# Tail of the last sequence: idle matmuls that keep the TensorEngine busy, a new interleaving of the feed-forward halves, and finer waits in the token mix

A Trainium2 kernel in raw Bass, reviewed for correctness before it was run.

## The reference

~~~python
import numpy as np
import jax
import jax.numpy as jnp
def _softmax(x, axis=-1):
    return jax.nn.softmax(x, axis=axis)
def _gelu(x):
    return jax.nn.gelu(x, approximate=True)
def _silu(x):
    return jax.nn.silu(x)
def _sigmoid(x):
    return jax.nn.sigmoid(x)
def _layernorm(x, axis=-1, eps=1e-05):
    m = jnp.mean(x, axis=axis, keepdims=True)
    v = jnp.var(x, axis=axis, keepdims=True)
    return (x - m) / jnp.sqrt(v + eps)
def _scatter_add(tgt, idx, src, axis=0):
    return tgt.at[idx].add(src)
def _segment_sum(src, seg, n):
    return jax.ops.segment_sum(src, seg, n)
kernel_name = 'mk_seq_postln_d1_jaxref_r8_047b36'
def setup_inputs(seed: int=0):
    np.random.seed(seed)
    _w = jnp.asarray
    def _L0_attn_setup():
        import jax, jax.numpy as jnp
        import numpy as np
        B, T, C = (4, 256, 128)
        NH = 16
        HS = C // NH
        key = jax.random.key(seed)
        k1, k2, k3, k4, k5 = jax.random.split(key, 5)
        s_in = 1.0 / np.sqrt(C)
        x = jax.random.normal(k1, (B, T, C), dtype=jnp.float32)
        w_attn = jax.random.normal(k2, (C, 3 * C), dtype=jnp.float32) * s_in
        b_attn = jnp.zeros((3 * C,), dtype=jnp.float32)
        w_proj = jax.random.normal(k3, (C, C), dtype=jnp.float32) * s_in
        b_proj = jnp.zeros((C,), dtype=jnp.float32)
        return {'x': x, 'w_attn': w_attn, 'b_attn': b_attn, 'w_proj': w_proj, 'b_proj': b_proj}
    _L0_attn_in = _L0_attn_setup()
    def _L0_ffn_setup():
        import jax, jax.numpy as jnp
        import numpy as np
        DIM = 128
        def _reference_tuple_inner(x, W_r, W_k, W_v, mu_r, mu_k):
            B, T, C = x.shape
            x_prev = jnp.concatenate([jnp.zeros((B, 1, C), x.dtype), x[:, :-1, :]], axis=1)
            xr = mu_r * x + (1.0 - mu_r) * x_prev
            xk = mu_k * x + (1.0 - mu_k) * x_prev
            r = jax.nn.sigmoid(jnp.einsum('btc,dc->btd', xr, W_r))
            k = jnp.einsum('btc,dc->btd', xk, W_k)
            k_act = jnp.square(jax.nn.relu(k))
            out = r * jnp.einsum('btc,dc->btd', k_act, W_v)
            new_state = x[:, -1, :]
            return (out, new_state)
        key = jax.random.key(seed)
        ks = jax.random.split(key, 6)
        B, T, C = (8, 256, DIM)
        x = jax.random.normal(ks[0], (B, T, C), dtype=jnp.float32)
        s = 1.0 / np.sqrt(C)
        W_r = jax.random.uniform(ks[1], (C, C), jnp.float32, -s, s)
        W_k = jax.random.uniform(ks[2], (C, C), jnp.float32, -s, s)
        W_v = jax.random.uniform(ks[3], (C, C), jnp.float32, -s, s)
        mu_r = jax.random.uniform(ks[4], (C,), jnp.float32)
        mu_k = jax.random.uniform(ks[5], (C,), jnp.float32)
        return {'x': x, 'W_r': W_r, 'W_k': W_k, 'W_v': W_v, 'mu_r': mu_r, 'mu_k': mu_k}
    _L0_ffn_in = _L0_ffn_setup()
    _d = {'L0_attn_x': _L0_attn_in['x'], 'L0_attn_w_attn': _L0_attn_in['w_attn'], 'L0_attn_b_attn': _L0_attn_in['b_attn'], 'L0_attn_w_proj': _L0_attn_in['w_proj'], 'L0_attn_b_proj': _L0_attn_in['b_proj'], 'L0_ffn_W_r': _L0_ffn_in['W_r'], 'L0_ffn_W_k': _L0_ffn_in['W_k'], 'L0_ffn_W_v': _L0_ffn_in['W_v'], 'L0_ffn_mu_r': _L0_ffn_in['mu_r'], 'L0_ffn_mu_k': _L0_ffn_in['mu_k']}
    _x0 = _d['L0_attn_x']
    _d['L0_attn_x'] = jax.random.normal(jax.random.fold_in(jax.random.key(seed), 1), (8, 512, 128), dtype=_x0.dtype)
    del _x0
    return _d
def reference(L0_attn_x, L0_attn_w_attn, L0_attn_b_attn, L0_attn_w_proj, L0_attn_b_proj, L0_ffn_W_r, L0_ffn_W_k, L0_ffn_W_v, L0_ffn_mu_r, L0_ffn_mu_k):
    def _L0_attn_ref(x, w_attn, b_attn, w_proj, b_proj):
        import jax, jax.numpy as jnp
        import numpy as np
        B, T, C = (4, 256, 128)
        NH = 16
        HS = C // NH
        Bsz, Tlen, Cdim = x.shape
        qkv = x @ w_attn + b_attn
        q, k, v = jnp.split(qkv, 3, axis=2)
        def heads(t):
            return t.reshape(Bsz, Tlen, NH, HS).transpose(0, 2, 1, 3)
        q, k, v = (heads(q), heads(k), heads(v))
        scale = 1.0 / np.sqrt(HS).astype(np.float32)
        att = jnp.einsum('bhqd,bhkd->bhqk', q, k) * scale
        causal = jnp.tril(jnp.ones((Tlen, Tlen), dtype=bool))
        att = jnp.where(causal, att, -jnp.inf)
        att = jax.nn.softmax(att, axis=-1)
        y = jnp.einsum('bhqk,bhkd->bhqd', att, v)
        y = y.transpose(0, 2, 1, 3).reshape(Bsz, Tlen, Cdim)
        return y @ w_proj + b_proj
    def _L0_ffn_ref(x, W_r, W_k, W_v, mu_r, mu_k):
        import jax, jax.numpy as jnp
        import numpy as np
        DIM = 128
        def _reference_tuple_inner(x, W_r, W_k, W_v, mu_r, mu_k):
            B, T, C = x.shape
            x_prev = jnp.concatenate([jnp.zeros((B, 1, C), x.dtype), x[:, :-1, :]], axis=1)
            xr = mu_r * x + (1.0 - mu_r) * x_prev
            xk = mu_k * x + (1.0 - mu_k) * x_prev
            r = jax.nn.sigmoid(jnp.einsum('btc,dc->btd', xr, W_r))
            k = jnp.einsum('btc,dc->btd', xk, W_k)
            k_act = jnp.square(jax.nn.relu(k))
            out = r * jnp.einsum('btc,dc->btd', k_act, W_v)
            new_state = x[:, -1, :]
            return (out, new_state)
        return _reference_tuple_inner(x, W_r, W_k, W_v, mu_r, mu_k)[0]
    x = L0_attn_x
    x = _layernorm(x + _L0_attn_ref(x, L0_attn_w_attn, L0_attn_b_attn, L0_attn_w_proj, L0_attn_b_proj), axis=-1)
    x = _layernorm(x + _L0_ffn_ref(x, L0_ffn_W_r, L0_ffn_W_k, L0_ffn_W_v, L0_ffn_mu_r, L0_ffn_mu_k), axis=-1)
    return x
_drawn_inputs = setup_inputs
def setup_inputs(seed=0):
    import zlib
    import numpy as np
    out = dict(_drawn_inputs(seed))
    spreads = {'L0_attn_b_attn': (0.0, 0.1), 'L0_attn_b_proj': (0.0, 0.1)}
    factors = {'L0_ffn_W_r': 3.02, 'L0_ffn_mu_r': 6.064}
    for name, (base, spread) in spreads.items():
        noise = np.random.default_rng([zlib.crc32(name.encode()), seed]).standard_normal(out[name].shape)
        drawn = base * np.exp(spread * noise) if base else spread * noise
        out[name] = jnp.asarray(drawn.astype(out[name].dtype))
    for name, factor in factors.items():
        out[name] = (out[name] * factor).astype(out[name].dtype)
    return out
~~~

## The kernel before

This version passed the check below.

Parts that the change does not touch are left out, as marked.

~~~python
from contextlib import ExitStack
import concourse.bass as bass
from concourse import mybir
F32 = mybir.dt.float32
BF16 = mybir.dt.bfloat16
U32 = mybir.dt.uint32
ALU = mybir.AluOpType
ACT = mybir.ActivationFunctionType
P = 128
NB, T, C = 8, 512, 128
NH = 16
HD = C // NH
NT = T // P
HG = 4
SLOTS = NH // HG
SCALE = float(HD) ** -0.5
EPS = 1e-5
LOWEST = -3.4e38
MASKED = -1e30
Q_PARTS = (0, 0, 0, 1, 1, 2)
K_PARTS = (0, 1, 2, 0, 1, 0)
BANDS = 8
MAX_BAND, MAX_STEP = len(Q_PARTS), 32
PAIRS = SLOTS // 2
SIDES = 2
STACKED = NH // SIDES
VW = 32
PCOL = (0, 512, 1024, 896)
PW = 1280
# ... lines 30 to 33 left out
EX_FILLS = fills((0,), (1, 3), 2, 0)
MX_FILLS = fills((3,), (2, 0), 1, 1)
EX_UNITS, MX_UNITS = len(EX_FILLS), len(MX_FILLS)
ZERO_AFTER = ((0, 4), (1, 8), (3, 8), (2, 10))
PV_ORDER = [t for t, _ in ZERO_AFTER]
STEPS = MX_UNITS
GROUPS = NB * SLOTS
UNITS = GROUPS * STEPS
PER_SEQ = SLOTS * STEPS
LEAD = 18
PV_AT = {1: 0, 3: 1, 6: 2, 8: 3}
ROW_DMAS = P // 32
PE_AT = {"xT": 0, "q": 2, "k": 9, "v": 12, "proj": 16, "x1T": 27, "kT": 33, "r": 37, "kv": 39}
ACT_AT = {"xT": 0, "q": 2, "q_full": 6, "k": 9, "k_full": 9, "q_mid": 10, "v": 12, "k_mid": 14, "norm2": 7, "norm2b": 13, "norm1": 23, "norm1b": 25, "share0": 27, "share1": 29, "share2": 30, "share3": 30, "kT": 34,
          "r": 36}
DVE_AT = {"aggregates2": 3, "rows1": 8, "rden1": 10, "ynT": 13, "add1": 16, "stats1": 18, "stats1b": 18, "aggregates1": 18, "rows0": 28, "rden0": 31, "gated": 39, "stats2": 2}
POOL_AT = {"deviations2": 2, "q_rest": 4, "k_rest": 9, "q_low": 11, "yn1": 8, "k_low": 13, "residual": 36, "deviations1": 21, "mix1": 29, "mix0": 30, "yn0": 30, "squares": 35, "add2": 38}
SP_AT = {"q_high": 6, "k_high": 9, "q_mid": 11, "q_low": 12, "k_mid": 14, "k_low": 14, "store": 15, "x_res": 2, "x_in": 20}
MX_BANKS, EX_BANKS = 3, 3
def head_of(g, h):
    return h * SLOTS + g
def side_of(g, h):
    s, p = divmod(h, HG // 2)
    return slice(s * P // SIDES, (s + 1) * P // SIDES), g * (HG // 2) + p
def place(unit):
    return unit // PER_SEQ, unit // STEPS, unit % STEPS
SHARED_ORDER = sorted(PE_AT, key=PE_AT.get)
HEAD_ORDER = "xT q k v wT bp".split()
def shared_uses():
    n, at = 0, {}
    for name in HEAD_ORDER:
        n += 1
        at[-1, name] = n
    for b in range(NB):
        for name in SHARED_ORDER:
            prev_missing = b == 0 and name in ("proj", "x1T", "kT", "r", "kv")
            next_missing = b == NB - 1 and name in ("xT", "q", "k", "v")
            if not (prev_missing or next_missing):
                n += 1
                at[b, name] = n
    return at
SHARED_USES = shared_uses()
def wait(eng, sem, value):
    if value > 0:
        eng.wait_ge(sem, value)
def block_kernel(nc, x, w_attn, b_attn, w_proj, b_proj, W_r, W_k, W_v, mu_r, mu_k, out):
    with ExitStack() as ctx:
        def sb(name, shape, dt=F32):
            return ctx.enter_context(nc.sbuf_tensor(name, shape, dt))
        def sem(name):
            return ctx.enter_context(nc.semaphore(name))
        ident = sb("ident", [P, P])
        mask_wide = sb("mask_wide", [P, T])
        neg_one = sb("neg_one", [2 * NH, T], BF16)
        zero_b = sb("zero_b", [2 * NH, T], BF16)
        w_in = sb("w_in", [P, 3 * C])
        w_q = sb("w_q", [P, C])
        w_k = sb("w_k", [P, C])
        w_o = sb("w_o", [P, C])
        w_ffn = sb("w_ffn", [P, 3, C])
        w_ffnT = sb("w_ffnT", [P, 3, C])
        b_q = sb("b_q", [P, 1])
        b_k = sb("b_k", [P, 1])
        b_v = sb("b_v", [P, 1])
        b_v_wide = sb("b_v_wide", [P, P])
        b_o = sb("b_o", [P, C])
        b_out = sb("b_out", [P, C])
        mu = [sb(f"mu{i}", [P, 1]) for i in range(2)]
        mu_rest = [sb(f"mu_rest{i}", [P, 1]) for i in range(2)]
        exponent = sb("exponent", [P, NT])
        x_in = [sb(f"x_in{i}", [P, NT, C]) for i in range(2)]
        x_res = [sb(f"x_res{i}", [P, NT, C]) for i in range(2)]
        xT = sb("xT", [P, T])
        q_part = sb("q_part", [P, 3, T], BF16)
        k_part = sb("k_part", [P, 3, T], BF16)
        q_full = sb("q_full", [P, T])
        k_full = sb("k_full", [P, T])
        q_rest = sb("q_rest", [P, T])
        k_rest = sb("k_rest", [P, T])
        q_st = [sb(f"q_st{i}", [P, STACKED, T], BF16) for i in range(2)]
        k_st = [sb(f"k_st{i}", [P, STACKED, T], BF16) for i in range(2)]
        vals = [sb(f"vals{i}", [P, NT, NH, VW]) for i in range(2)]
        yn = sb("yn", [P, T // 32, 2, 2, HD])
        ynT = sb("ynT", [P, T])
        h1 = sb("h1", [P, NT, C])
        x1 = sb("x1", [P, NT, C])
        mix_cur = [sb(f"mix_cur{i}", [P, T]) for i in range(2)]
        mix_prev = [sb(f"mix_prev{i}", [P, T]) for i in range(2)]
        mixT = [sb(f"mixT{i}", [P, T]) for i in range(2)]
        gate = sb("gate", [P, NT, C])
        relu = sb("relu", [P, T])
        kact = sb("kact", [P, T])
        gated = sb("gated", [P, NT, C])
        h2 = sb("h2", [P, NT, C])
        o_sb = sb("o_sb", [P, NT, C])
        stats = [sb(f"stats{i}", [P, NT, 6]) for i in range(2)]
        mv = [sb(f"mv{i}", [P, NT, 2]) for i in range(2)]
        var_eps = [sb(f"var_eps{i}", [P, NT]) for i in range(2)]
        rstd = [sb(f"rstd{i}", [P, NT]) for i in range(2)]
        neg_mean = [sb(f"neg_mean{i}", [P, NT]) for i in range(2)]
        shift = [sb(f"shift{i}", [P, NT]) for i in range(2)]
        m_max = [sb(f"m_max{i}", [P, HG, NT]) for i in range(2)]
        masked = [sb(f"masked{i}", [P, T]) for i in range(6)]
        m_part = sb("m_part", [P, SIDES, 2, HG // 2 * NT], BF16)
        m_turn = [sb(f"m_turn{i}", [P, 32], BF16) for i in range(2)]
        probs = [sb(f"probs{i}", [P, HG, PW]) for i in range(2)]
        y_rows = sb("y_rows", [P, T // 32, VW])
        rden = sb("rden", [P, T // 32, 2])
        def bank_of(name):
            return ctx.enter_context(nc.psum_tensor(name, [P, T], F32))
        mx_ps = [bank_of(f"mx_ps{i}") for i in range(MX_BANKS)]
        ex_ps = [bank_of(f"ex_ps{i}") for i in range(EX_BANKS)]
        pv_ps = bank_of("pv_ps")
        sh_ps = bank_of("sh_ps")
        w_in_loaded, w_loaded = sem("w_in_loaded"), sem("w_loaded")
        b_q_loaded, b_k_loaded, vecs_loaded = sem("b_q_loaded"), sem("b_k_loaded"), sem("vecs_loaded")
        xin_loaded = [sem(f"xin_loaded{i}") for i in range(2)]
        xres_loaded = [sem(f"xres_loaded{i}") for i in range(2)]
        ident_ready, row_consts = sem("ident_ready"), sem("row_consts")
        q_zeroed, k_zeroed = sem("q_zeroed"), sem("k_zeroed")
        vals_ready, small_consts = sem("vals_ready"), sem("small_consts")
        mask_ready = sem("mask_ready")
        w_qk_ready, b_v_ready, mu_ready = sem("w_qk_ready"), sem("b_v_ready"), sem("mu_ready")
        ones_stacked = [sem(f"ones_stacked{i}") for i in range(2)]
        q_stacked, k_stacked = sem("q_stacked"), sem("k_stacked")
        rows_stacked = sem("rows_stacked")
        mx_full, mx_read = sem("mx_full"), sem("mx_read")
        ex_full, exp_done = sem("ex_full"), sem("exp_done")
        m_hi, m_lo, m_turned = sem("m_hi"), sem("m_lo"), sem("m_turned")
        causal = sem("causal")
        pv_done, rows_done, rden_done = sem("pv_done"), sem("rows_done"), sem("rden_done")
        yn_done, ynT_done = sem("yn_done"), sem("ynT_done")
        sh_full, sh_read = sem("sh_full"), sem("sh_read")
        high = [sem("q_high"), sem("k_high")]
        rest_done = [sem("q_rest_done"), sem("k_rest_done")]
        mid = [sem("q_mid"), sem("k_mid")]
        low = [sem("q_low"), sem("k_low")]
        xres_ready = sem("xres_ready")
        bn = [sem("bn1"), sem("bn2")]
        mean_var = [sem("mean_var1"), sem("mean_var2")]
        var_ready = [sem("var_ready1"), sem("var_ready2")]
        rstd_ready = [sem("rstd_ready1"), sem("rstd_ready2")]
        neg_mean_ready = [sem("neg_mean_ready1"), sem("neg_mean_ready2")]
        shift_ready = [sem("shift_ready1"), sem("shift_ready2")]
        x1_done, o_done, h2_done = sem("x1_done"), sem("o_done"), sem("h2_done")
        key_shares, mixed = sem("key_shares"), sem("mixed")
        kact_done = sem("kact_done")
        stored = sem("stored")
        rows_half, rden_half = sem("rows_half"), sem("rden_half")
        yn_half, ynT_half, proj_half = sem("yn_half"), sem("ynT_half"), sem("proj_half")
        h1_half, x1T_half = sem("h1_half"), sem("x1T_half")
        prev_half, mixed_half, kT_half = sem("prev_half"), sem("mixed_half"), sem("kT_half")
        relu_half = sem("relu_half")
        kact_half, r_half, gate_half = sem("kact_half"), sem("r_half"), sem("gate_half")
# ... lines 188 to 190 left out
        Q_DMAS = 16 * (len(Q_PARTS) + 1)
        K_DMAS = 16 * len(K_PARTS)
        ROWS_STACKED = 16 * ROW_DMAS
# ... lines 194 to 201 left out
        def load_bias(eng, bias, i, loaded):
            for side in range(SIDES):
                for p in range(HG // 2):
                    first = side * P // SIDES
                    heads = b_attn[i * C + first + p * SLOTS * HD:i * C + first + (p + 1) * SLOTS * HD]
                    eng.dma_start(bias[first + p:first + P // SIDES:HG // 2, :], heads.rearrange("(g d a) -> d g a", d=HD, a=1),
                                  allow_slow_non_contiguous=True).then_inc(loaded, 16)
        def stack_part(eng, which, part, b):
            st, part_of, stacked = ((q_st[b % 2], q_part, q_stacked), (k_st[b % 2], k_part, k_stacked))[which]
            wait(eng, (high, mid, low)[part][which], b + 1)
            for band, band_part in enumerate((Q_PARTS, K_PARTS)[which]):
                if band_part == part:
                    eng.dma_start(st[band::BANDS, :, :], part_of[:, part, :]).then_inc(stacked, 16)
        x1T_ps = kv_ps = [mx_ps[0], ex_ps[0]]
        proj_ps = kT_ps = [mx_ps[1], ex_ps[1]]
        r_ps = [mx_ps[2], pv_ps]
        HALF = T // 2
        half_tiles = lambda half: range(half * NT // 2, (half + 1) * NT // 2)
        half_cols = lambda half: slice(half * HALF, (half + 1) * HALF)
        half_blocks = lambda half: slice(half * HALF // 32, (half + 1) * HALF // 32)
        in_bank = lambda t: slice(t * P % HALF, t * P % HALF + P)
        block = ctx.enter_context(nc.Block())
        @block.sync
        def _(sp):
# ... lines 226 to 246 left out
            stack_part(sp, 0, 2, 0)
            for w, wd in enumerate((W_r, W_k, W_v)):
                sp.dma_start(w_ffn[:, w, :], wd).then_inc(w_loaded, 16)
            sp.dma_start(w_o[:, :], w_proj).then_inc(w_loaded, 16)
            sp.dma_start(b_v[:, :], b_attn[2 * C:3 * C].rearrange("(p a) -> p a", a=1)).then_inc(vecs_loaded, 16)
            sp.dma_start(b_o[:, :], b_proj.partition_broadcast(P)).then_inc(vecs_loaded, 16)
            for i, m in enumerate((mu_r, mu_k)):
                sp.dma_start(mu[i][:, :], m.rearrange("(p a) -> p a", a=1)).then_inc(vecs_loaded, 16)
            sp.dma_start(x_in[1][:, :, :], x_d[1]).then_inc(xin_loaded[1], 16)
# ... lines 256 to 295 left out
        def _(pe):
            mm = pe.matmul
            def free_bank(name, b):
                wait(pe, sh_read, SHARED_USES[b, name] - 1)
# ... lines 300 to 304 left out
            def product4(name, b, lhs, rhs):
                free_bank(name, b)
                for t in range(NT):
                    last = mm(sh_ps[:, t * P:(t + 1) * P], lhs[:, t * P:(t + 1) * P], rhs, start=True, stop=True)
                last.then_inc(sh_full, 1)
            def product(name, b, lhs, rhs):
                free_bank(name, b)
                mm(sh_ps[:, :], lhs, rhs, start=True, stop=True).then_inc(sh_full, 1)
            def x_transposed(step_b, b):
                wait(pe, xin_loaded[b % 2], (b // 2 + 1) * 16)
# ... lines 315 to 322 left out
            def maxima(unit):
# ... lines 324 to 328 left out
                ps, at = mx_ps[unit % MX_BANKS], 0
                for h, t in MX_FILLS[u][1]:
                    n, (side, slot) = (t + 1) * P, side_of(group % SLOTS, h)
                    last = mm(ps[:, at:at + n], q_st[b % 2][side, slot, t * P:(t + 1) * P], k_st[b % 2][side, slot, 0:n],
                              start=True, stop=True)
                    at += n
                last.then_inc(mx_full, 1)
            def logits(unit):
                b, group, u = place(unit)
                if u == 0:
                    wait(pe, rows_stacked, (group + 1) * ROWS_STACKED)
                wait(pe, exp_done, unit - EX_BANKS + 1)
                ps, at = ex_ps[unit % EX_BANKS], 0
                for h, t in EX_FILLS[u][1]:
                    n, (side, slot) = T - t * P, side_of(group % SLOTS, h)
                    last = mm(ps[:, at:at + n], k_st[b % 2][side, slot, t * P:(t + 1) * P], q_st[b % 2][side, slot, t * P:T],
                              start=True, stop=True)
                    at += n
                last.then_inc(ex_full, 1)
            def weighted_values(group, t):
                b, g = divmod(group, SLOTS)
                wait(pe, causal, group * NT + PV_ORDER.index(t) + 1)
                if t == 0 and g % 2 == 0:
                    wait(pe, rows_done, group // 2)
                if t == 0 and g == 0:
                    wait_read(pe, "v", b - 1)
                for h in range(HG):
                    last = mm(pv_ps[h * VW:(h + 1) * VW, t * P:T], vals[b % 2][:, t, head_of(g, h), :],
                              probs[group % 2][:, h, PCOL[t]:PCOL[t] + T - t * P],
                              start=(t == 0 and g % 2 == 0), stop=(t == PV_ORDER[-1] and g % 2 == 1),
                              skip_group_check=True)
                if t == PV_ORDER[-1]:
                    last.then_inc(pv_done, 1)
            def project(step_b, b):
                wait(pe, ynT_done, b + 1)
                product4("proj", step_b, ynT, w_o[:, :])
            def x1_transposed(step_b, b):
                wait(pe, x1_done, b * NT + NT)
                transpose4("x1T", step_b, lambda t: x1[:, t, :])
            def ffn_in(step_b, b):
                wait(pe, mixed, b * 2 + 1)
                product("kT", step_b, w_ffnT[:, 1, :], mixT[1][:, :])
            def ffn_gate(step_b, b):
                wait(pe, mixed, b * 2 + 2)
                product4("r", step_b, mixT[0], w_ffnT[:, 0, :])
            def ffn_out(step_b, b):
                wait(pe, kact_done, b + 1)
                product4("kv", step_b, kact, w_ffnT[:, 2, :])
            pe.wait_ge(ident_ready, 2)
            x_transposed(-1, 0)
            pe.wait_ge(w_qk_ready, 4)
            queries(-1)
            keys(-1)
            values(-1)
            pe.wait_ge(ones_stacked[0], 16)
            for unit in range(LEAD):
                maxima(unit)
                if unit == LEAD - 8:
                    pe.wait_ge(w_loaded, 64)
                    free_bank("wT", -1)
                    for w in range(3):
                        last = pe.transpose(sh_ps[:, w * P:(w + 1) * P], w_ffn[:, w, :], ident[:, :])
                    last.then_inc(sh_full, 1)
                if unit == LEAD - 5:
                    pe.wait_ge(b_v_ready, 1)
                    free_bank("bp", -1)
                    mm(sh_ps[:, 0:C], b_v_wide[:, :], w_o[:, :], start=True, stop=True).then_inc(sh_full, 1)
            pe.wait_ge(ones_stacked[1], 16)
            for unit in range(UNITS):
                logits(unit)
                if unit + LEAD < UNITS:
                    maxima(unit + LEAD)
                b, at = divmod(unit, PER_SEQ)
                if at % STEPS in PV_AT and unit >= STEPS:
                    weighted_values(unit // STEPS - 1, PV_ORDER[PV_AT[at % STEPS]])
                if has_next(b):
                    if at == PE_AT["xT"]:
                        x_transposed(b, b + 1)
                    if at == PE_AT["q"]:
                        queries(b)
                    if at == PE_AT["k"]:
                        keys(b)
                    if at == PE_AT["v"]:
                        values(b)
                if has_prev(b):
                    if at == PE_AT["proj"]:
                        project(b, b - 1)
                    if at == PE_AT["x1T"]:
                        x1_transposed(b, b - 1)
                    if at == PE_AT["kT"]:
                        ffn_in(b, b - 1)
                    if at == PE_AT["r"]:
                        ffn_gate(b, b - 1)
                    if at == PE_AT["kv"]:
                        ffn_out(b, b - 1)
            last_b = NB - 1
            for t in PV_ORDER:
                weighted_values(GROUPS - 1, t)
            for half in range(2):
                pe.wait_ge(ynT_half, half + 1)
                for t in half_tiles(half):
                    last = mm(proj_ps[half][:, in_bank(t)], ynT[:, t * P:(t + 1) * P], w_o[:, :], start=True, stop=True)
                last.then_inc(proj_half, 1)
            for half in range(2):
                pe.wait_ge(x1_done, last_b * NT + half_tiles(half).stop)
                for t in half_tiles(half):
                    last = pe.transpose(x1T_ps[half][:, in_bank(t)], x1[:, t, :], ident[:, :])
                last.then_inc(x1T_half, 1)
            for half in range(2):
                cols = half_cols(half)
                pe.wait_ge(mixed_half, 2 * half + 1)
                mm(kT_ps[half][:, 0:HALF], w_ffnT[:, 1, :], mixT[1][:, cols], start=True, stop=True
                   ).then_inc(kT_half, 1)
                pe.wait_ge(mixed_half, 2 * half + 2)
                for t in half_tiles(half):
                    last = mm(r_ps[half][:, in_bank(t)], mixT[0][:, t * P:(t + 1) * P], w_ffnT[:, 0, :],
                              start=True, stop=True)
                last.then_inc(r_half, 1)
            for half in range(2):
                pe.wait_ge(kact_half, half + 1)
                for t in half_tiles(half):
                    last = mm(kv_ps[half][:, in_bank(t)], kact[:, t * P:(t + 1) * P], w_ffnT[:, 2, :],
                              start=True, stop=True)
                last.then_inc(kv_half, 1)
        @block.scalar
        def _(act):
            def copy(name, b, dst, cols=T):
                wait_full(act, name, b)
                act.activation(dst, sh_ps[0:dst.shape[0], 0:cols], ACT.Copy).then_inc(sh_read, 1)
            def exps(unit):
                b, group, u = place(unit)
                if u == 0:
                    wait(act, pv_done, group - 1)
                wait(act, ex_full, unit + 1)
                src = ex_ps[unit % EX_BANKS][:, :]
                (h, t), *more = EX_FILLS[u][1]
                if (h + 1, t) in more:
                    src = src.rearrange("p (h q) -> p h q", h=2)
                    dst = probs[group % 2][:, h:h + 2, PCOL[t]:PCOL[t] + T - t * P]
                else:
                    dst = probs[group % 2][:, h, PCOL[t]:PCOL[t] + T]
                act.activation(dst, src, ACT.Exp, scale=SCALE).then_inc(exp_done, 1)
            q_and_k = (("q", q_part, q_full, q_rest, b_q), ("k", k_part, k_full, k_rest, b_k))
            def highs(i, step_b, b):
                name, part, _, _, bias = q_and_k[i]
                wait(act, (q_stacked, k_stacked)[i], b * (Q_DMAS, K_DMAS)[i])
                wait_full(act, name, step_b)
                act.activation(part[:, 0, :], sh_ps[:, :], ACT.Identity, bias=bias[:, 0:1]).then_inc(high[i], 1)
            def fulls(i, step_b, b):
                name, _, full, _, bias = q_and_k[i]
                wait(act, rest_done[i], b - 1)
                act.activation(full[:, :], sh_ps[:, :], ACT.Identity, bias=bias[:, 0:1]).then_inc(sh_read, 1)
            def mids(i, step_b, b):
                name, part, _, rest, _ = q_and_k[i]
                if b == 0:
                    wait_read(act, name, step_b)
                else:
                    wait(act, rest_done[i], b)
# ... lines 487 to 538 left out
            wait_full(act, "wT", -1)
            act.activation(w_ffnT[:, 0:2, :].rearrange("p w c -> p (w c)"), sh_ps[:, 0:2 * C], ACT.Copy)
            act.activation(w_ffnT[:, 2, :], sh_ps[:, 2 * C:3 * C], ACT.Copy, scale=0.5).then_inc(sh_read, 1)
            act.wait_ge(vals_ready, 6)
            act.wait_ge(mu_ready, 2)
            for unit in range(UNITS):
                exps(unit)
                b, at = divmod(unit, PER_SEQ)
                if has_next(b):
                    if at == ACT_AT["xT"]:
                        copy("xT", b, xT[:, :])
                    for i, name in enumerate(("q", "k")):
                        if at == ACT_AT[name]:
                            highs(i, b, b + 1)
# ... lines 553 to 577 left out
            for half in range(2):
                first, n = (1, HALF) if half == 0 else (HALF + 1, HALF - 1)
                act.wait_ge(x1T_half, half + 1)
                for i in (1, 0):
                    act.activation(mix_prev[i][:, first:first + n], x1T_ps[half][:, 0:n], ACT.Copy,
                                   scale=mu_rest[i][:, 0:1]).then_inc(prev_half, 1)
            for half in range(2):
                tiles, cols = half_tiles(half), half_cols(half)
                act.wait_ge(kT_half, half + 1)
                act.activation(relu[:, cols], kT_ps[half][:, 0:HALF], ACT.Relu).then_inc(relu_half, 1)
                act.wait_ge(r_half, half + 1)
                act.activation(gate[:, tiles.start:tiles.stop, :],
                               r_ps[half][:, 0:HALF].rearrange("p (t c) -> p t c", c=C), ACT.Tanh, scale=0.5
                               ).then_inc(gate_half, 1)
        @block.vector
        def _(dve):
# ... lines 594 to 635 left out
                wait(dve, bn[i], b * NT + NT)
                for t in range(NT):
                    dve.bn_aggr(mv[i][:, t, :], stats[i][:, t, :]).then_inc(mean_var[i], 1)
            def attention_added(step_b, b):
                wait(dve, xres_ready, b + 1)
                wait(dve, x1_done, b * NT)
                wait_full(dve, "proj", step_b)
                dve.tensor_tensor(h1[:, :, :], sh_ps[:, :].rearrange("p (t c) -> p t c", t=NT), x_res[b % 2][:, :, :],
                                  ALU.add).then_inc(sh_read, 1)
            def attention_statistics(step_b, b, tiles=range(NT)):
                wait_read(dve, "proj", step_b)
                statistics(0, b, h1, tiles)
            def ffn_gated(step_b, b):
                wait(dve, h2_done, b)
                wait_full(dve, "kv", step_b)
                wait_read(dve, "r", step_b)
                dve.scalar_tensor_tensor(out=gated[:, :, :], in0=gate[:, :, :], scalar=1.0,
                                         in1=sh_ps[:, :].rearrange("p (t c) -> p t c", t=NT),
                                         op0=ALU.add, op1=ALU.mult).then_inc(sh_read, 1)
            def ffn_statistics(b):
                wait(dve, h2_done, b + 1)
                statistics(1, b, h2, range(NT))
            q_and_k = (("q", q_part, q_rest, b_q), ("k", k_part, k_rest, b_k))
            def first_rests(i):
                name, part, rest, bias = q_and_k[i]
                dve.wait_ge(high[i], 1)
                wait_full(dve, name, -1)
                dve.scalar_tensor_tensor(out=rest[:, :], in0=sh_ps[:, :], scalar=bias[:, 0:1], in1=part[:, 0, :],
                                         op0=ALU.add, op1=ALU.subtract).then_inc(sh_read, 1)
            def first_lows(i):
                _, part, rest, _ = q_and_k[i]
                dve.wait_ge(mid[i], 1)
                dve.tensor_tensor(part[:, 2, :], rest[:, :], part[:, 1, :], ALU.subtract).then_inc(low[i], 1)
            dve.memset(q_st[0][:, 0:STACKED // 2, :].bitcast(U32), 0).then_inc(q_zeroed, 1)
            dve.wait_ge(w_in_loaded, 16)
            for i, w in enumerate((w_q, w_k)):
                for side in range(SIDES):
                    half = slice(side * C // SIDES, (side + 1) * C // SIDES)
                    dve.tensor_copy(w[:, half].rearrange("p (d g i) -> p d g i", d=HD, g=SLOTS),
                                    w_in[:, i * C:(i + 1) * C][:, half].rearrange("p (i g d) -> p d g i", d=HD, g=SLOTS)
                                    ).then_inc(w_qk_ready, 1)
            dve.memset(q_st[0][:, STACKED // 2:STACKED, :].bitcast(U32), 0).then_inc(q_zeroed, 1)
            dve.wait_ge(b_q_loaded, 64)
            first_rests(0)
            first_lows(0)
            dve.wait_ge(b_k_loaded, 64)
            first_rests(1)
            first_lows(1)
            dve.memset(q_st[1][:, :, :].bitcast(U32), 0).then_inc(q_zeroed, 1)
            dve.wait_ge(mask_ready, 2)
            for unit in range(LEAD):
                reduce_maxima(unit)
                if unit == LEAD - 9:
                    dve.wait_ge(vecs_loaded, 64)
                    dve.tensor_copy(b_v_wide[:, :], b_v[:, 0:1].to_broadcast([P, P])).then_inc(b_v_ready, 1)
                    for i in range(2):
                        dve.tensor_scalar(mu_rest[i][:, :], mu[i][:, :], -1.0, 1.0, ALU.mult, ALU.add).then_inc(mu_ready, 1)
                if unit == LEAD - 3:
                    wait_full(dve, "bp", -1)
                    dve.tensor_tensor(b_out[:, :], sh_ps[:, 0:C], b_o[:, :], ALU.add).then_inc(sh_read, 1)
            for unit in range(UNITS):
                if unit + LEAD < UNITS:
                    reduce_maxima(unit + LEAD)
                b, at = divmod(unit, PER_SEQ)
                if at == DVE_AT["rows0"]:
                    rows_back(b, 0)
                if at == DVE_AT["rden0"]:
# ... lines 703 to 729 left out
            for half in range(2):
                dve.transpose(y_rows[:, half_blocks(half), :].rearrange("p a w -> p (a w)"), pv_ps[:, half_cols(half)]
                              ).then_inc(rows_half, 1)
            for half in range(2):
# ... lines 734 to 742 left out
            wait_full(dve, "proj", last_b)
            for half in range(2):
                dve.wait_ge(yn_half, half + 1)
                dve.transpose(ynT[:, half_cols(half)], yn[:, half_blocks(half), :, :, :].rearrange("p a j s d -> p (a j s d)")
                              ).then_inc(ynT_half, 1)
            def sum_statistics(i, half, total, total_done):
                tiles = half_tiles(half)
                dve.wait_ge(total_done, half + 1)
                for t in tiles:
                    dve.bn_stats(stats[i][:, t, :], total[:, t, :]).then_inc(bn[i], 1)
                dve.wait_ge(bn[i], last_b * NT + tiles.stop)
                for t in tiles:
                    dve.bn_aggr(mv[i][:, t, :], stats[i][:, t, :]).then_inc(mean_var[i], 1)
            def half_normed(i, half, total, dst, done):
                dve.wait_ge(rstd_ready[i], last_b + half + 1)
                for t in half_tiles(half):
                    dve.tensor_scalar(dst[:, t, :], total[:, t, :], mv[i][:, t, 0:1], rstd[i][:, t:t + 1],
                                      ALU.subtract, ALU.mult).then_inc(done, 1)
            dve.wait_ge(xres_ready, NB)
            dve.wait_ge(x1_done, last_b * NT)
            dve.wait_ge(rstd_ready[0], last_b)
            for half in range(2):
                tiles = half_tiles(half)
                dve.wait_ge(proj_half, half + 1)
                dve.tensor_tensor(h1[:, tiles.start:tiles.stop, :],
                                  proj_ps[half][:, 0:HALF].rearrange("p (t c) -> p t c", c=C),
                                  x_res[last_b % 2][:, tiles.start:tiles.stop, :], ALU.add).then_inc(h1_half, 1)
                sum_statistics(0, half, h1, h1_half)
            dve.wait_ge(h2_done, last_b)
            for half in range(2):
                half_normed(0, half, h1, x1, x1_done)
            dve.wait_ge(rstd_ready[1], last_b)
            for half in range(2):
                dve.wait_ge(prev_half, 2 * half + 2)
                cols = half_cols(half)
                for i in (1, 0):
                    dve.scalar_tensor_tensor(out=mixT[i][:, cols], in0=x1T_ps[half][:, 0:HALF], scalar=mu[i][:, 0:1],
                                             in1=mix_prev[i][:, cols], op0=ALU.mult, op1=ALU.add
                                             ).then_inc(mixed_half, 1)
            for half in range(2):
                cols = half_cols(half)
                dve.wait_ge(relu_half, half + 1)
                dve.tensor_tensor(kact[:, cols], relu[:, cols], relu[:, cols], ALU.mult).then_inc(kact_half, 1)
            dve.wait_ge(o_done, last_b * NT)
            for half in range(2):
                tiles = half_tiles(half)
                here = slice(tiles.start, tiles.stop)
                dve.wait_ge(kv_half, half + 1)
                dve.wait_ge(gate_half, half + 1)
                dve.scalar_tensor_tensor(out=gated[:, here, :], in0=gate[:, here, :], scalar=1.0,
                                         in1=kv_ps[half][:, 0:HALF].rearrange("p (t c) -> p t c", c=C),
                                         op0=ALU.add, op1=ALU.mult).then_inc(gated_half, 1)
                dve.wait_ge(gated_half, half + 1)
                dve.tensor_tensor(h2[:, here, :], gated[:, here, :], x1[:, here, :], ALU.add).then_inc(h2_half, 1)
                sum_statistics(1, half, h2, h2_half)
            dve.wait_ge(stored, 16 * last_b)
            for half in range(2):
                half_normed(1, half, h2, o_sb, o_done)
        @block.gpsimd
        def _(pool):
            def zero_behind(group, t):
                after = dict(ZERO_AFTER)[t]
                wait(pool, exp_done, group * EX_UNITS + after)
                blocks = probs[group % 2][:, :, PCOL[t]:PCOL[t] + P]
                pool.affine_select(out=blocks, in_=blocks, compare_op=ALU.is_ge, fill=0.0, base=0,
                                   pattern=[[0, HG], [1, P]], channel_multiplier=-1).then_inc(causal, 1)
            q_and_k = (("q", q_part, q_full, q_rest), ("k", k_part, k_full, k_rest))
            def rests(i, step_b, b):
                name, part, full, rest = q_and_k[i]
# ... lines 812 to 841 left out
            def mix(i, step_b, b):
# ... lines 843 to 846 left out
                if has_prev(b):
                    wait_full(pool, ("r", "kT")[i], step_b - 1)
                pool.tensor_tensor(mixT[i][:, :], mix_cur[i][:, :], mix_prev[i][:, :], ALU.add).then_inc(mixed, 1)
            def squares(step_b):
                wait_read(pool, "kT", step_b)
# ... lines 852 to 869 left out
            pool.memset(zero_b[:, :], 0.0).then_inc(row_consts, 1)
            pool.memset(k_st[0][:, :, :].bitcast(U32), 0).then_inc(k_zeroed, 1)
            pool.memset(mask_wide[:, :], 0.0).then_inc(mask_ready, 1)
            pool.wait_ge(mask_ready, 1)
            pool.affine_select(out=mask_wide[:, T - P:T], in_=mask_wide[:, T - P:T], compare_op=ALU.is_ge,
                               fill=MASKED, base=0, pattern=[[-1, P]], channel_multiplier=1).then_inc(mask_ready, 1)
            values_prepared(0)
            pool.memset(k_st[1][:, :, :].bitcast(U32), 0).then_inc(k_zeroed, 1)
            values_prepared(1)
            pool.memset(exponent[:, :], -0.5).then_inc(small_consts, 1)
# ... lines 880 to 883 left out
            for unit in range(UNITS):
# ... lines 885 to 895 left out
                if has_next(b):
                    for i, name in enumerate(("q", "k")):
                        if at == POOL_AT[f"{name}_rest"]:
                            rests(i, b, b + 1)
# ... lines 900 to 926 left out
_INS = ["L0_attn_x", "L0_attn_w_attn", "L0_attn_b_attn", "L0_attn_w_proj", "L0_attn_b_proj",
        "L0_ffn_W_r", "L0_ffn_W_k", "L0_ffn_W_v", "L0_ffn_mu_r", "L0_ffn_mu_k"]
def kernel(**inputs):
# ... lines 930 to 935 left out
    for name in _INS:
        a = _np.ascontiguousarray(inputs[name])
        arrays[f"in_{name}_dram"] = a
        args.append(nc.dram_tensor(f"in_{name}_dram", a.shape, _mybir.dt.from_np(a.dtype), kind="ExternalInput").ap())
    shape = inputs["L0_attn_x"].shape
    args.append(nc.dram_tensor("out_0_dram", shape, _mybir.dt.float32, kind="ExternalOutput").ap())
# ... lines 942 to 945 left out
~~~

## The change

The change shortens the tail after the last attention group. A zeroed bf16 tile feeds dummy matmuls into the otherwise unused bank `ex_ps[2]`, so that the PE array stays busy and its clock stays high while it waits for other engines. The feed-forward products of the two halves are interleaved, so that the first half's output product need not wait for the second half's gate. VectorE starts the key mix of each half as soon as its own `mix_prev` share is written, instead of waiting for both shares.

~~~diff
--- before.py
+++ after.py
@@ -82,8 +82,9 @@
             return ctx.enter_context(nc.sbuf_tensor(name, shape, dt))
         def sem(name):
             return ctx.enter_context(nc.semaphore(name))
         ident = sb("ident", [P, P])
+        idle = sb("idle", [P, T], BF16)
         mask_wide = sb("mask_wide", [P, T])
         neg_one = sb("neg_one", [2 * NH, T], BF16)
         zero_b = sb("zero_b", [2 * NH, T], BF16)
         w_in = sb("w_in", [P, 3 * C])
@@ -148,8 +149,9 @@
         w_in_loaded, w_loaded = sem("w_in_loaded"), sem("w_loaded")
         b_q_loaded, b_k_loaded, vecs_loaded = sem("b_q_loaded"), sem("b_k_loaded"), sem("vecs_loaded")
         xin_loaded = [sem(f"xin_loaded{i}") for i in range(2)]
         xres_loaded = [sem(f"xres_loaded{i}") for i in range(2)]
+        idle_ready = sem("idle_ready")
         ident_ready, row_consts = sem("ident_ready"), sem("row_consts")
         q_zeroed, k_zeroed = sem("q_zeroed"), sem("k_zeroed")
         vals_ready, small_consts = sem("vals_ready"), sem("small_consts")
         mask_ready = sem("mask_ready")
@@ -358,8 +360,11 @@
                               start=(t == 0 and g % 2 == 0), stop=(t == PV_ORDER[-1] and g % 2 == 1),
                               skip_group_check=True)
                 if t == PV_ORDER[-1]:
                     last.then_inc(pv_done, 1)
+            def turn_idle(times):
+                for _ in range(times):
+                    mm(ex_ps[2][:, :], idle[:, 0:P], idle[:, :], start=True, stop=True)
             def project(step_b, b):
                 wait(pe, ynT_done, b + 1)
                 product4("proj", step_b, ynT, w_o[:, :])
             def x1_transposed(step_b, b):
@@ -373,8 +378,9 @@
                 product4("r", step_b, mixT[0], w_ffnT[:, 0, :])
             def ffn_out(step_b, b):
                 wait(pe, kact_done, b + 1)
                 product4("kv", step_b, kact, w_ffnT[:, 2, :])
+            pe.wait_ge(idle_ready, 1)
             pe.wait_ge(ident_ready, 2)
             x_transposed(-1, 0)
             pe.wait_ge(w_qk_ready, 4)
             queries(-1)
@@ -423,34 +429,43 @@
                         ffn_out(b, b - 1)
             last_b = NB - 1
             for t in PV_ORDER:
                 weighted_values(GROUPS - 1, t)
+            turn_idle(5)
             for half in range(2):
                 pe.wait_ge(ynT_half, half + 1)
                 for t in half_tiles(half):
                     last = mm(proj_ps[half][:, in_bank(t)], ynT[:, t * P:(t + 1) * P], w_o[:, :], start=True, stop=True)
                 last.then_inc(proj_half, 1)
+            turn_idle(9)
             for half in range(2):
                 pe.wait_ge(x1_done, last_b * NT + half_tiles(half).stop)
                 for t in half_tiles(half):
                     last = pe.transpose(x1T_ps[half][:, in_bank(t)], x1[:, t, :], ident[:, :])
                 last.then_inc(x1T_half, 1)
-            for half in range(2):
-                cols = half_cols(half)
+            def tail_ffn_in(half):
                 pe.wait_ge(mixed_half, 2 * half + 1)
-                mm(kT_ps[half][:, 0:HALF], w_ffnT[:, 1, :], mixT[1][:, cols], start=True, stop=True
+                mm(kT_ps[half][:, 0:HALF], w_ffnT[:, 1, :], mixT[1][:, half_cols(half)], start=True, stop=True
                    ).then_inc(kT_half, 1)
+            def tail_gate(half):
                 pe.wait_ge(mixed_half, 2 * half + 2)
                 for t in half_tiles(half):
                     last = mm(r_ps[half][:, in_bank(t)], mixT[0][:, t * P:(t + 1) * P], w_ffnT[:, 0, :],
                               start=True, stop=True)
                 last.then_inc(r_half, 1)
-            for half in range(2):
+            def tail_ffn_out(half):
                 pe.wait_ge(kact_half, half + 1)
                 for t in half_tiles(half):
                     last = mm(kv_ps[half][:, in_bank(t)], kact[:, t * P:(t + 1) * P], w_ffnT[:, 2, :],
                               start=True, stop=True)
                 last.then_inc(kv_half, 1)
+            turn_idle(2)
+            tail_ffn_in(0)
+            tail_gate(0)
+            tail_ffn_in(1)
+            tail_ffn_out(0)
+            tail_gate(1)
+            tail_ffn_out(1)
         @block.scalar
         def _(act):
             def copy(name, b, dst, cols=T):
                 wait_full(act, name, b)
@@ -665,8 +680,9 @@
             def first_lows(i):
                 _, part, rest, _ = q_and_k[i]
                 dve.wait_ge(mid[i], 1)
                 dve.tensor_tensor(part[:, 2, :], rest[:, :], part[:, 1, :], ALU.subtract).then_inc(low[i], 1)
+            dve.memset(idle[:, :].bitcast(U32), 0).then_inc(idle_ready, 1)
             dve.memset(q_st[0][:, 0:STACKED // 2, :].bitcast(U32), 0).then_inc(q_zeroed, 1)
             dve.wait_ge(w_in_loaded, 16)
             for i, w in enumerate((w_q, w_k)):
                 for side in range(SIDES):
@@ -772,11 +788,11 @@
             for half in range(2):
                 half_normed(0, half, h1, x1, x1_done)
             dve.wait_ge(rstd_ready[1], last_b)
             for half in range(2):
-                dve.wait_ge(prev_half, 2 * half + 2)
                 cols = half_cols(half)
-                for i in (1, 0):
+                for n, i in enumerate((1, 0)):
+                    dve.wait_ge(prev_half, 2 * half + n + 1)
                     dve.scalar_tensor_tensor(out=mixT[i][:, cols], in0=x1T_ps[half][:, 0:HALF], scalar=mu[i][:, 0:1],
                                              in1=mix_prev[i][:, cols], op0=ALU.mult, op1=ALU.add
                                              ).then_inc(mixed_half, 1)
             for half in range(2):
~~~

## The check

The check is the build for the chip, then a run in the instruction-level simulator with its race detector on. The run must end, and the outputs must be finite and agree with the reference within bounds. The ways it can end:

A. it passes
B. a data race: two accesses to the same memory (SBUF, PSUM or DRAM) that nothing orders, a PSUM bank conflict among them
C. a semaphore race: a wait that different increments can meet, or an increment or clear that is not ordered with a wait and can change what the wait sees
D. deadlock or hang: instructions wait on each other for ever, whether the build finds the cycle, the simulator stops, or the run times out
E. NaN or inf turns up in an output or on the way
F. wrong values: finite, but they differ from the reference by more than the check allows
G. a read of memory that was never written or still holds another tile's data, or an access out of bounds
H. the build refuses the kernel: no space, an operand or instruction that the hardware rules do not allow, or a check of the builder such as low-precision accumulation
I. the chip stops the program with an error

## The review, before the run

**Token mix in the tail (riskiest).** For each half, ScalarE runs two activations, `for i in (1, 0)`. Both read `x1T_ps[half][:, 0:n]`, and each increments `prev_half`. VectorE then reads `x1T_ps[half][:, 0:HALF]` as `in0` of its two `scalar_tensor_tensor` instructions.

The old wait, `dve.wait_ge(prev_half, 2 * half + 2)`, held VectorE until both ScalarE reads of that bank had finished. The new wait is `2 * half + n + 1`, which gives 1, 2, 3, 4.

- As data dependencies these values are right. Count 1 means `mix_prev[1]` of half 0 is written, and count 2 means `mix_prev[0]` is. Column 256, which half 1 reads, was written by the half 0 activation, and counts 3 and 4 cover it.
- As bank accesses they are not. At `prev_half` = 1, VectorE starts reading `x1T_ps[0]` = `mx_ps[0]` while ScalarE's second activation reads the same bank on the same 128 partitions. Nothing orders the two.
- At `prev_half` = 3 the same pair meets on `x1T_ps[1]` = `ex_ps[0]`.

The durations make a real overlap near certain. The ScalarE read takes about 280 + 0.833·256 ≈ 490 ns, and the VectorE read takes about (120 + 256)/0.96 ≈ 390 ns. VectorE starts when the first activation ends, which is when the second is running.

The Trainium skill's page "PSUM — Partial Sum Buffer" says two different engines on one bank and quadrant collide even when both only read. In the rest of the code shown, each bank has one reading engine at a time. For example, `first_rests` waits on `high[i]`, and `mids` then waits for the read. The old wait kept that rule here.

**Idle matmuls.** `turn_idle` writes `ex_ps[2]`.
- Its last reader is the exp of unit 317 (317 % 3 = 2; UNITS = 320).
- Before the first `turn_idle(5)`, PE has passed `wait(pe, causal, ...)` for the last group's t = 2. GpSimd increments that only after `exp_done` reaches `group * EX_UNITS + 10`, which covers every exp.
- No tail alias uses `ex_ps[2]`: `x1T_ps`, `proj_ps` and `r_ps` take `mx_ps[0..2]`, `ex_ps[0..1]` and `pv_ps`.
- Repeated PE writes stay in PE order, each with `start=True, stop=True`. Safe.

**`idle` contents.** The memset through `bitcast(U32)` covers all [128, 512] bf16 values. `pe.wait_ge(idle_ready, 1)` orders it before any use. The shapes, 128 stationary columns and 512 output columns, fit one bank. Safe.

**Reordered products.** The PE order is kT0, r0, kT1, kv0, r1, kv1.
- kv0 overwrites `mx_ps[0]`. PE has already waited for `mixed_half` 3, so both VectorE reads of half 0 are done. The second of those reads waited for `prev_half` 2, so ScalarE's reads are done too.
- kv1 overwrites `ex_ps[0]` after r1 waited for `mixed_half` 4. Safe.
- r1 writes `pv_ps`, whose row transposes precede the projection. Safe.
- kT1 writes `ex_ps[1]`, read earlier as `proj_ps[1]` before the statistics. Safe.

**Deadlock.** kv0 needs `kact_half` 1, which needs relu of half 0, which needs `kT_half` 1, already issued. VectorE's second-half mix needs only `prev_half` 4, which does not depend on the new order. ScalarE's relu of half 1 needs `r_half` 1 and `kT_half` 2, both issued before kv0. There is no cycle.

**Semaphores.** `prev_half` is raised only by ScalarE and `mixed_half` only by VectorE, each in program order. Every final count of 4 is reached. One more semaphore still fits in the 256 on the core, of which some are reserved.

**Space and numerics.** `idle` costs 1 KiB per partition on top of roughly 170 KiB. PSUM allocation is unchanged at eight banks. No arithmetic changes, and the zeros written to `ex_ps[2]` are never read.

**Least trusted place:** `dve.wait_ge(prev_half, 2 * half + n + 1)`. The remaining doubt is whether the detector counts two reads of one bank as a conflict. If it counts only pairs with a write, the version passes.

Chances: A 0.31, B 0.62, C 0.01, D 0.02, E 0.01, F 0.01, G 0.01, H 0.01, I 0.00.

Forecast: B

## The result

The version failed with a data race.

~~~text
PsumBankConflict: PSUM bank conflict (core 0): DVE READ(mx_ps0) and the earlier Activation READ(mx_ps0) both use PSUM bank 0, partitions 0-31, and nothing orders them: the earlier instruction is Activation instruction #503 and engine DVE is only synchronized with Activation instructions through #502. Two engines may not access one 2048-byte PSUM bank within the same 32-partition quadrant at the same time, reads included and whether or not their bytes overlap (here partitions 0-127 on Activation and 0-127 on DVE): the bank is one single-ported RAM per partition and the hardware does not arbitrate. On trn2 the NEFF runs to completion and NRT reports TRAINIUM_NC_ERROR_TYPE_PSUM_COLLISION (NRT_EXEC_COMPLETED_WITH_ERR, code 1004), a colliding read can return corrupted data and a colliding Activation or DVE write is mostly dropped; measured for every pairing of a PE write, an Activation read or write and a DVE read or write in one block, clean across quadrants and across banks. Order the two with a semaphore wait, or put them on different banks. (neuron-cc's scheduler fences such pairs, in a pass concourse does not run; Tile serializes the accesses to each PSUM bank.)
Prior Instruction I-4232 : ACT Activation out=[dt.float32@mix_prev0_set+1:[[512, 128], [1, 256]]] in=[dt.float32@mx_ps0_set:[[512, 128], [1, 256]], 0, dt.float32@mu_rest0_set:[[1, 128], [1, 1]], 0] func=ActivationFunctionType.Copy  update:S[prev_half]++1
Current Instruction I-5711 : DVE TensorScalarPtr wait:S[prev_half]>=1 out=[dt.float32@mixT1_set:[[512, 128], [1, 256]]] in=[dt.float32@mx_ps0_set:[[512, 128], [1, 256]], dt.float32@mu1_set:[[1, 128], [1, 1]], dt.float32@mix_prev1_set:[[512, 128], [1, 256]]] op0=AluOpType.mult reverse0=False op1=AluOpType.add reverse1=False apply_transpose=False is_tensor_scalar_addr=False is_scalar_tensor_tensor=True is_tensor_tensor_scan=False negate_second_output=False  update:S[mixed_half]++1
~~~

## The repair

A later version passed the same check. Against the failing version:

~~~diff
--- before.py
+++ after.py
@@ -783,21 +783,21 @@
                 dve.tensor_tensor(h1[:, tiles.start:tiles.stop, :],
                                   proj_ps[half][:, 0:HALF].rearrange("p (t c) -> p t c", c=C),
                                   x_res[last_b % 2][:, tiles.start:tiles.stop, :], ALU.add).then_inc(h1_half, 1)
                 sum_statistics(0, half, h1, h1_half)
             dve.wait_ge(h2_done, last_b)
             for half in range(2):
                 half_normed(0, half, h1, x1, x1_done)
             dve.wait_ge(rstd_ready[1], last_b)
             for half in range(2):
+                dve.wait_ge(prev_half, 2 * half + 2)
                 cols = half_cols(half)
-                for n, i in enumerate((1, 0)):
-                    dve.wait_ge(prev_half, 2 * half + n + 1)
+                for i in (1, 0):
                     dve.scalar_tensor_tensor(out=mixT[i][:, cols], in0=x1T_ps[half][:, 0:HALF], scalar=mu[i][:, 0:1],
                                              in1=mix_prev[i][:, cols], op0=ALU.mult, op1=ALU.add
                                              ).then_inc(mixed_half, 1)
             for half in range(2):
                 cols = half_cols(half)
                 dve.wait_ge(relu_half, half + 1)
                 dve.tensor_tensor(kact[:, cols], relu[:, cols], relu[:, cols], ALU.mult).then_inc(kact_half, 1)
             dve.wait_ge(o_done, last_b * NT)
             for half in range(2):
~~~

## Why

**The fault.** In the tail, ScalarE writes the previous-token shares of each half with two activations under `for i in (1, 0):`. Both read the same bank, `x1T_ps[half][:, 0:n]`, and each ends with `.then_inc(prev_half, 1)`. VectorE then reads that bank again as `in0=x1T_ps[half][:, 0:HALF]`. Since `x1T_ps = kv_ps = [mx_ps[0], ex_ps[0]]`, half 0 lies in `mx_ps[0]`.

The change replaced one wait per half with `dve.wait_ge(prev_half, 2 * half + n + 1)`, taken before each of the two mixes. The values are 1 and 2 for half 0, and 3 and 4 for half 1. As a data dependency this is exact: count 1 means `mix_prev[1]` of half 0 is written, which is all the first mix takes from ScalarE.

The old wait had also kept the two engines off one bank. At count 1, ScalarE's first activation is done, but the second, which writes `mix_prev[0]`, still has to read `mx_ps[0]` or is reading it. Nothing holds VectorE back from reading that bank at the same time.

The tool's two instructions fit this. The prior one is the activation with `out=[dt.float32@mix_prev0_set+1` and `in=[dt.float32@mx_ps0_set`. That is `i` = 0, half 0: its output starts at column 1, where half 0 has `first` = 1. The current one carries `wait:S[prev_half]>=1` and writes `mixT1_set`, so it is `n` = 0, `i` = 1, half 0. The message says VectorE "is only synchronized with Activation instructions through #502", while the activation in question is #503. The wait falls one activation short.

By the same arithmetic, half 1 has the same gap at count 3, on `ex_ps[0]`. Only one report is printed, so nothing shown confirms that second conflict. The second mix of each half is sound, because counts 2 and 4 cover both activations.

**The repair.** `dve.wait_ge(prev_half, 2 * half + 2)` returns before the inner loop, and the per-`n` wait goes. At count 2 both reads of `mx_ps[0]` have completed, and at count 4 both reads of `ex_ps[0]` have. The increments sit on the activations themselves, so this is a real order between the engines and not a silenced check. While VectorE mixes half 0, ScalarE can go on to the shares of half 1 in `ex_ps[0]` and then, once `kT_half` is 1, to the relu of half 0 in `mx_ps[1]`; both are other banks. Going from `for n, i in enumerate((1, 0))` back to `for i in (1, 0)` only removes the unused counter.

The price is that the key mix again waits for the other share, so the gain this part of the change sought is given up.

**What has nothing to do with it.** The repair leaves `idle`, `idle_ready`, the three `turn_idle` calls and the order `tail_ffn_in(0)`, `tail_gate(0)`, `tail_ffn_in(1)`, `tail_ffn_out(0)`, `tail_gate(1)`, `tail_ffn_out(1)` untouched. The repaired version passes with all of them.

**Not settled.** No output values of the failing version are shown, and nothing shown measures how long the two reads overlap. Whether the idle matmuls or the new order save time is not shown either.

## On a chip

Yes, wherever the two reads overlap in time: the Trainium skill's page "PSUM — Partial Sum Buffer" reports that a ScalarE read and a VectorE read of one bank and quadrant raise the collision error (status 1004), with the colliding readers mostly getting wrong data. The tool message names the same error and says a colliding read can return corrupted data, but no run of this kernel on a chip is shown, so the overlap here is an estimate from the order in the code.

## The review in hindsight

The review found the fault at the line that caused it and forecast the right letter. The deciding step was to ask two separate questions of the new wait. Its values are "right" as data dependencies; "as bank accesses they are not", because ScalarE's second activation still reads `mx_ps[0]` when `prev_half` is 1. That is the pair the tool reports.

One weight can be questioned. It gave A 0.31 on the doubt "whether the detector counts two reads of one bank as a conflict", although the skill page it cited counts reads against reads explicitly on the chip. That page says nothing of the detector, so some doubt was fair.

Its "near certain" overlap rests on duration formulas that no run here confirms. The tool's finding needed only the missing order.

Its closures for the idle matmuls, the reordered products and the deadlock question agree with the repaired version, which keeps those lines and passes.

## What to carry to other kernels

When a wait is loosened to the exact count that the data needs, list everything else the old count ordered, above all which engines are still reading the same PSUM bank. Two reads by different engines of one bank and 32-partition quadrant need an order even though neither writes. If several instructions of one engine read a bank and each increments the semaphore, another engine that uses the bank next must be ordered after the last of them, or its operand must lie in another bank or quadrant.
